# A change to a kernel

A Trainium2 kernel in raw Bass. Each change is traced through the code before it is run; then its result is given, and at the end why.

## The inputs

The reference program's inputs, by name, type and shape:

~~~text
x: float32 [8192, 128]
adj: int32 [8192, 8192]
L1_gnn_W: float32 [128, 128]
L1_gnn_a: float32 [256, 1]
L2_gnn_W: float32 [128, 128]
L2_gnn_a: float32 [256, 1]
L3_gnn_W: float32 [128, 128]
L3_gnn_a: float32 [256]
~~~

## The kernel

This version passes the check below. Parts that the changes do not touch are left out, as marked.

~~~python
from contextlib import ExitStack
import concourse.bass as bass
from concourse import mybir
F32 = mybir.dt.float32
BF16 = mybir.dt.bfloat16
FP8 = mybir.dt.float8e4
I32 = mybir.dt.int32
U32 = mybir.dt.uint32
U8 = mybir.dt.uint8
U16 = mybir.dt.uint16
ALU = mybir.AluOpType
ACT = mybir.ActivationFunctionType
AXX = mybir.AxisListType.X
P = 128
N = 8192
F = 128
T = N // P
WORD = 16
WPG = P // WORD
COLS = 2 * WPG
NW = N // WORD
EXPONENT = 0x7F800000
TOP_BIT = 2.0 ** WORD
MORE = 8
DEEP = 4
SLOTS = 24
SIZES = (12, 3, 2, 2, 5)
GROUPS = len(SIZES)
FIRST = [sum(SIZES[:g]) for g in range(GROUPS)]
SURE = 2
HALF = SLOTS // 2
LATER = 2
SRT = (SLOTS + 7) // 8 * 8
CI = 512
NC = N // CI
TC = CI // P
# ... lines 37 to 40 left out
PW = N // PIECES
# ... lines 42 to 56 left out
S = N // W
# ... lines 58 to 72 left out
def hold(eng, sem, value):
    eng.wait_ge(sem, value)
    if not isinstance(value, int):
        eng.sem_inc(SPARE[0], 1)
# ... lines 77 to 91 left out
class Steps:
    def __init__(self, eng, sem, base=0):
        self.eng, self.sem, self.base, self.n = eng, sem, base, 0
    def did(self, ins):
        self.n += 1
        ins.then_inc(self.sem, 1)
    def settle(self):
        if self.base + self.n > 0:
            self.eng.wait_ge(self.sem, self.base + self.n)
    def do(self, ins):
        self.did(ins)
        self.settle()
# ... lines 104 to 110 left out
    def did(self, ins):
        self.n += 1
        ins.then_inc(self.sem, 1)
    def settle(self):
        n, self.n = self.n, 0
        self.wait(n)
    def do(self, ins):
        self.did(ins)
        self.settle()
# ... lines 120 to 127 left out
    def did(self, ins):
        self.n += 1
        ins.then_inc(self.sem, 1)
    def settle(self):
        n, self.n = self.n, 0
        self.wait(n)
    def do(self, ins):
        self.did(ins)
        self.settle()
def neighbour_max(nc, x, adj, mask_t, x_ext, nm, deg, consts, constants):
    ident_b, ident, powers, code_no, firsts, row_no, sel, found, due, stats = consts
    nohas = found
    with ExitStack() as ctx:
        sb = lambda n, s, d: ctx.enter_context(nc.sbuf_tensor(n, s, d))
        sem = SEMS[0]
        adjb = sb("adjb", [P, PIECES, PW], I32)
        stage = sb("stage", [P, 2, T, CI], FP8)
        lone = sb("lone", [P, 2, 2, CI], FP8)
        top = sb("top", [P, 2, CI], F32)
        merged = sb("merged", [P, CI], F32)
        ring = sb("ring", [P, SLOTS, F], F32)
        xs = sb("xs", [P, 3, T, F], BF16)
        codes = sb("codes", [P, NW], F32)
        opens = sb("opens", [P, T, WPG], F32)
        top_bit = sb("top_bit", [P, 1], F32)
        keys = sb("keys", [P, NW + (DEEP - 1) * MORE], F32)
        many = sb("many", [P, MORE], F32)
# ... lines 155 to 162 stand in the diff
        need = sb("need", [P, 2, 4], BF16)
        need_i = sb("need_i", [1, 2, 4], I32)
        missed = sb("missed", [P, 1], F32)
        missed_all = sb("missed_all", [P, 1], F32)
        flag = sb("flag", [P, 1], I32)
        ones = sb("ones", [P, 1], BF16)
        tp = [ctx.enter_context(nc.psum_tensor(f"tp{i}", [P, TRB, P], BF16)) for i in range(2)]
        tally = ctx.enter_context(nc.psum_tensor("tally", [P, T, COLS], F32))
        first_ps = ctx.enter_context(nc.psum_tensor("first_ps", [P, 2, CI], F32))
        sums = ctx.enter_context(nc.psum_tensor("sums", [P, 2, CI], F32))
        cnt, code_ps, before = tally[:, :, COLS - 1], tally[:, :, 0:WPG], tally[:, :, WPG:COLS - 1]
        spare_sums = tally[:, :, :].rearrange("p t c -> p (t c)")[:, 0:2 * CI].rearrange("p (a n) -> p a n", a=2)
        sums_of = lambda n, lasts: spare_sums if lasts and n > TC * 2 and n % 2 else sums[:, :, :]
        turned_ps = tp[1][:, :, :].rearrange("p a b -> p (a b)").bitcast(F32)
        need_ps = tp[1][0:1, 0, 0:8].bitcast(F32)
        high = keys[:, 0:NW]
        low_half = adjb[:, :, :].bitcast(BF16).rearrange("p h (n two) -> p h n two", two=2)[:, :, :, 0]
        constants_on_pool, constants_on_vector, again = constants(merged)
        x_in = [sem(f"x_in{k}") for k in range(XQ)]
        sel_made = sem("sel_made")
        x_copied = sem("x_copied")
# ... lines 184 to 188 left out
        low_in = sem("low_in")
# ... lines 190 to 199 left out
        need_made = sem("need_made")
# ... lines 201 to 210 left out
        idx_ready = sem("idx_ready")
        upper_free = sem("upper_free")
        lower_free = sem("lower_free")
        rest_free = sem("rest_free")
        gathered = sem("gathered")
        blanked = sem("blanked")
        rest_ready = sem("rest_ready")
# ... lines 218 to 226 left out
        lim = xs[:, :, :, :].rearrange("p k t f -> p (k t f)").bitcast(F32)[:, 0:N]
        FJ = 32
        xb = stage[:, 0, :, :].rearrange("p a b -> p (a b)").bitcast(F32)[:, 0:FJ * F]
        fb_rows = stage[:, 1, :, :].rearrange("p a b -> p (a b)").bitcast(I32)
# ... lines 231 to 233 left out
        bn = keys[:, 0:6 * T].rearrange("p (t s) -> p t s", s=6)
        @block.sync
        def _(sp):
            for h in range(PIECES):
                sp.dma_start(adjb[:, h, :], adj[0:P, h * PW:(h + 1) * PW]).then_inc(adj_in[h], 16)
            def rows(t):
                for h in range(PIECES):
                    hold(sp, transposed, (t - 1) * 8 + (h + 1) * HT)
                    sp.dma_start(adjb[:, h, :], adj[bass.ds(t * P, P), h * PW:(h + 1) * PW]).then_inc(adj_in[h], 16)
            for t in range(1, TC):
                for k in SPLIT_BEHIND[t]:
                    quarter = slice(k * T // XQ, (k + 1) * T // XQ)
                    sp.dma_start(nm[:, quarter, :], x.rearrange("(t p) f -> p t f", p=P)[:, quarter, :]).then_inc(x_in[k], 16)
# ... lines 247 to 249 left out
            sp.wait_ge(transposed, T * 8)
            sp.dma_start(x_again, x.rearrange("(t p) f -> p t f", p=P)).then_inc(x_back, 16)
            sp.wait_ge(flag_ready, 1)
            more = sp.value_load(flag[0:1, 0:1], min_val=0, max_val=1)
            with sp.If(more != 0):
                with sp.Fori(0, T) as t:
                    hold(sp, fb_adj_used, t + 1)
                    sp.dma_start(fb_rows, adj[bass.ds(t * P, P), :]).then_inc(fb_adj, 16)
                    with sp.Fori(0, N // FJ) as s:
                        hold(sp, fb_step, (t * (N // FJ) + s) * 3 + 1)
                        sp.dma_start(
                            xb, x[bass.ds(s * FJ, FJ), :].rearrange("j f -> (j f)").partition_broadcast(P),
                        ).then_inc(fb_x, 16)
        @block.gpsimd
# ... lines 264 to 270 stand in the diff
            sel_steps.do(nc.gpsimd.memset(sel[:, :, :], 0.0))
            for k in range(3):
                rows = range(3 * k, (3, 6, 7)[k])
# ... lines 274 to 280 stand in the diff
            pool.sem_inc(blanked, 1)
            for free in (upper_free, lower_free, rest_free):
                pool.sem_inc(free, 1)
            def gather(k, first, number, done):
                for s in range(first, first + number):
                    pool.indirect_dma_start(ring[:, s, :], None, x_ext,
                                            bass.IndirectOffsetOnAxis(ap=idx[:, k, s:s + 1], axis=0)).then_inc(done, 16)
            def report():
                extra.wait(0)
                blanks.wait(0)
                pool.sem_inc(rest_ready, 1)
            def tile(t, k, paced=True):
                def follow(part):
                    if paced:
                        hold(pool, transposed, t * 8 + LATER * 8 + part)
                hold(pool, idx_ready, t + 1)
# ... lines 297 to 305 left out
                hold(pool, rest_free, t + 1)
                gather(k, FIRST[1], SIZES[1], low_in)
                pool.reg_add(extra.reg, extra.reg, 16 * SIZES[1])
                hold(pool, need_in, t + 1)
                for g in range(SURE, GROUPS):
                    rows = pool.value_load(need_i[0:1, k, g - SURE:g - SURE + 1], min_val=0, max_val=P)
                    with pool.If(rows != 0):
                        gather(k, FIRST[g], SIZES[g], low_in)
                        pool.reg_add(extra.reg, extra.reg, 16 * SIZES[g])
                    with pool.If(rows == 0):
                        nc.gpsimd.memset(ring[:, FIRST[g]:FIRST[g] + SIZES[g], :], -BIG).then_inc(blanked, 1)
# ... lines 317 to 324 left out
            for quad in range(NC - 1):
                at = slice(quad * TC, (quad + 1) * TC)
                pool.wait_ge(rows_step, quad + 1)
                nc.gpsimd.tensor_tensor(out=nm[:, at, :], in0=nm[:, at, :], in1=x_again[:, at, :], op=ALU.add).then_inc(x_added, 1)
            pool.wait_ge(missed_ready, 1)
            nc.gpsimd.partition_all_reduce(missed_all[:, :], missed[:, :], P, bass.bass_isa.ReduceOp.max).then_inc(missed_shared, 1)
        @block.scalar
        def _(act):
# ... lines 333 to 337 left out
            def phase(t, q, k, turn=True, needs=True, pairs=None, quad=None):
                if 1 <= t <= T:
                    act.wait_ge(counted, t)
                    nc.scalar.activation(opens[:, :, 1:WPG], before, ACT.Relu, bias=top_bit[:, 0:1], scale=-TOP_BIT).then_inc(opens_made, 1)
# ... lines 342 to 377 left out
        def _(pe):
# ... lines 379 to 387 left out
            def rows_in_need(s, k, turns):
                hold(pe, evacuated, (s + 2) * 8 + 2 if turns else T * 8 + 2)
                hold(pe, need_made, s + 1)
                nc.tensor.matmul(need_ps, ones[:, :], need[:, k % 2, :], start=True, stop=True).then_inc(need_summed, 1)
# ... lines 392 to 412 left out
            def turn_top(quad):
                hold(pe, top_merged, quad + 1)
                for k in range(TC):
                    last = nc.tensor.transpose(turned_ps[:, k * P:(k + 1) * P], merged[:, k * P:(k + 1) * P], ident[:, :])
# ... lines 417 to 463 left out
                        phase((it * 2 + q) * TC + k, q, k, quad=it * 2 + q - 1)
            for k in range(TC):
                phase(T + k, 0, k, turns=False, needs=k < 2, quad=NC - 1)
            turn_top(NC - 1)
        @block.vector
        def _(dve):
            constants_on_vector(dve)
            dve.sem_inc(sums_used, 1)
            dve.sem_inc(cnt_used, 1)
            steps = Steps(dve, dve_step)
            side = Steps(dve, side_step)
            tree = Steps(dve, ring_step)
            nc.vector.memset(top[:, 0, 0:F], -BIG).then_inc(low_ready, 1)
# ... lines 477 to 482 stand in the diff
                dve.wait_ge(x_in[i], 16)
                for k in range(3):
                    nc.vector.tensor_copy(xs[:, k, at, :], nm[:, at, :]).then_inc(split, 1)
                    dve.wait_ge(split, 5 * i + 2 * k + 1)
                    if k < 2:
                        nc.vector.tensor_tensor(out=nm[:, at, :], in0=nm[:, at, :], in1=xs[:, k, at, :], op=ALU.subtract).then_inc(split, 1)
                        dve.wait_ge(split, 5 * i + 2 * k + 2)
            def pair(p, n, lasts):
                sums = sums_of(n, lasts)
                if lasts and n > TC * 2:
                    hold(dve, sums_used, p + 1)
                hold(dve, sums_ready, p + 1)
                if n == 0:
                    nc.vector.tensor_copy(top[:, :, :], sums).then_inc(sums_used, 1)
                else:
                    nc.vector.tensor_tensor(out=top[:, :, :], in0=top[:, :, :], in1=sums, op=ALU.max).then_inc(sums_used, 1)
            def larger(to, first, second, number):
                tree.settle()
                return nc.vector.tensor_tensor(out=ring[:, to:to + number, :], in0=ring[:, first:first + number, :],
                                               in1=ring[:, second:second + number, :], op=ALU.max)
            def into(s, first, second):
                tree.settle()
                one = lambda i: nm[:, bass.ds(s, 1), :] if i is None else ring[:, i:i + 1, :]
                return nc.vector.tensor_tensor(out=nm[:, bass.ds(s, 1), :], in0=one(first), in1=one(second), op=ALU.max)
            def merge(quad):
                hold(dve, sums_used, (quad + 1) * (T // 2) + 1)
                nc.vector.tensor_tensor(out=merged[:, :], in0=top[:, 0, :], in1=top[:, 1, :], op=ALU.max).then_inc(top_merged, 1)
            def take_top(quad):
                hold(dve, top_turned, quad + 1)
                tiles = nm[:, bass.ds(quad * TC, TC), :].rearrange("p k f -> p (k f)")
                nc.vector.tensor_tensor(out=tiles, in0=tiles, in1=turned_ps, op=ALU.max).then_inc(top_used, 1)
            rows_done = Steps(dve, rows_step)
            def lowest_of(quad):
                at = slice(quad * TC, (quad + 1) * TC)
                rows_done.did(nc.vector.tensor_reduce(lowest[:, at], nm[:, at, :], axis=AXX, op=ALU.min))
            def between(n):
# ... lines 519 to 525 stand in the diff
                rows_done.settle()
                dve.wait_ge(x_added, NC - 1)
                for t in range(T):
                    rows_done.did(nc.vector.bn_stats(bn[:, t, :], nm[:, t, :]))
                rows_done.settle()
                for t in range(T):
                    rows_done.did(nc.vector.bn_aggr(stats[:, t, :], bn[:, t, :]))
                rows_done.settle()
            def phase(t, k, extracts=True, finishes=True, quad=None, tops=True):
                s = t - 1
                old = t - 3
                h = HALF
                tops = tops and quad is not None and k == 0
                def bits(ap):
                    return ap.bitcast(I32)
# ... lines 541 to 549 left out
                if finishes:
                    hold(dve, gathered, (old + 1) * 16 * SIZES[0])
                    larger(0, 0, h // 2, h // 2).then_inc(upper_free, 1)
                if extracts:
                    hold(dve, counted, s + 1)
                    hold(dve, opens_made, s + 1)
                    steps.did(nc.vector.tensor_tensor(out=bits(by_group(high)), in0=bits(code_ps), in1=bits(opens[:, :, :]), op=ALU.bitwise_and))
                    side.did(nc.vector.tensor_scalar(junk, cnt, -1.0, 0.0, ALU.add, ALU.max))
                    side.did(nc.vector.tensor_reduce(deg[:, bass.ds(s, 1)], cnt, axis=AXX, op=ALU.add))
# ... lines 559 to 563 left out
                if finishes:
                    hold(dve, upper_free, old + 2)
                    tree.did(larger(0, 0, h // 4, h // 4))
                if finishes:
                    tree.did(larger(0, 0, 1, 1))
                if extracts:
                    side.settle()
                    side.did(nc.vector.tensor_reduce(due[:, bass.ds(s, 1)], junk, axis=AXX, op=ALU.add))
                step(1)
                if extracts:
                    steps.settle()
                    side.settle()
                    nc.vector.tensor_tensor(out=by_group(x), in0=code_ps, in1=by_group(high), op=ALU.subtract).then_inc(cnt_used, 1)
                if finishes:
                    into(old, 0, 2).then_inc(lower_free, 1)
                if extracts:
                    hold(dve, cnt_used, s + 2)
                    steps.do(nc.vector.tensor_scalar(bits(high), bits(x), EXPONENT, None, ALU.bitwise_and))
                    steps.did(nc.vector.tensor_tensor(out=x, in0=x, in1=high, op=ALU.subtract))
                step(2)
# ... lines 584 to 624 stand in the diff
                step(5)
                for r in range(1, SRT // 8):
                    if extracts:
                        steps.settle()
                        steps.did(nc.vector.match_replace(out=keys[:, :], in_to_replace=srt[:, 8 * r - 8:8 * r], in_values=keys[:, :], imm_value=0.0))
                        steps.settle()
                        steps.did(nc.vector.max(out=srt[:, 8 * r:8 * r + 8], in_=keys[:, :]))
# ... lines 632 to 643 stand in the diff
                    nc.vector.scalar_tensor_tensor(out=idx[:, (k + 1) % 2, :], in0=pad[:, :], scalar=row_no[:, 0:1], in1=base[:, :], op0=ALU.max, op1=ALU.min).then_inc(idx_ready, 1)
            for t in range(1, TC):
                phase(t, t, finishes=t >= 3)
                for i in SPLIT_BEHIND[t]:
                    split_quarter(i)
            dve.wait_ge(low_in, 16)
            for k in range(TC):
                phase(TC + k, k, quad=0, tops=False)
            for quad in range(2, NC):
                for k in range(TC):
                    phase(quad * TC + k, k, quad=quad - 1)
            for k in range(TC):
                phase(T + k, k, extracts=k < 1, finishes=k < 3, quad=NC - 1)
            merge(NC - 1)
            take_top(NC - 1)
# ... lines 659 to 664 stand in the diff
            dve.wait_ge(x_back, 16)
            last = slice(T - TC, T)
            rows_done.did(nc.vector.tensor_tensor(out=nm[:, last, :], in0=nm[:, last, :], in1=x_again[:, last, :], op=ALU.add))
            steps.do(nc.vector.scalar_tensor_tensor(out=lowest, in0=lowest, scalar=0.0, in1=deg[:, :], op0=ALU.is_le, op1=ALU.mult))
            steps.do(nc.vector.tensor_scalar(lowest, lowest, 1.0, None, ALU.min))
            steps.do(nc.vector.tensor_tensor(out=due[:, :], in0=due[:, :], in1=lowest, op=ALU.max))
            nc.vector.tensor_reduce(missed[:, :], due[:, :], axis=AXX, op=ALU.max).then_inc(missed_ready, 1)
            steps.do(nc.vector.tensor_scalar(nohas[:, :], deg[:, :], 0.0, None, ALU.is_equal))
            row_statistics()
            dve.wait_ge(flag_ready, 1)
            for q in range(2):
                dve.wait_ge(stage_out[q], NC // 2 * STORES * 16)
            more = dve.value_load(flag[0:1, 0:1], min_val=0, max_val=1)
            with dve.If(more != 0):
                dve.sem_inc(fb_adj_used, 1)
                dve.sem_inc(fb_step, 1)
                chunks = N // FJ
                with dve.Fori(0, T) as t:
                    hold(dve, fb_adj, (t + 1) * 16)
                    nc.vector.tensor_scalar(lim, fb_rows, 0.0, 2.0, ALU.not_equal, ALU.mult).then_inc(nm_done, 1)
                    hold(dve, nm_done, t * 3 + 1)
                    nc.vector.tensor_scalar(lim, lim, -1.0, BIG, ALU.add, ALU.mult).then_inc(nm_done, 1)
                    nc.vector.memset(ring[:, 0, :], -BIG).then_inc(nm_done, 1)
                    hold(dve, nm_done, t * 3 + 3)
                    with dve.Fori(0, chunks) as s:
                        n = (t * chunks + s) * 3 + 1
                        hold(dve, fb_x, (t * chunks + s + 1) * 16)
                        nc.vector.tensor_tensor(
                            out=tmp.rearrange("p (j f) -> p j f", f=F), in0=xb.rearrange("p (j f) -> p j f", f=F),
                            in1=lim[:, bass.ds(s * FJ, FJ)].unsqueeze(2).to_broadcast([P, FJ, F]), op=ALU.min).then_inc(fb_step, 1)
                        hold(dve, fb_step, n + 1)
                        nc.vector.tensor_reduce(ring[:, 1, :], tmp.rearrange("p (j f) -> p f j", f=F), axis=AXX, op=ALU.max).then_inc(fb_step, 1)
                        hold(dve, fb_step, n + 2)
                        nc.vector.tensor_tensor(out=ring[:, 0, :], in0=ring[:, 0, :], in1=ring[:, 1, :], op=ALU.max).then_inc(fb_step, 1)
                        hold(dve, fb_step, n + 3)
                    nc.vector.tensor_copy(nm[:, bass.ds(t, 1), :].rearrange("p o f -> p (o f)"), ring[:, 0, :]).then_inc(fb_adj_used, 1)
                    hold(dve, fb_adj_used, t + 2)
                rows_done.did(nc.vector.tensor_scalar(lowest, nohas[:, :], -1.0, 1.0, ALU.mult, ALU.add))
                rows_done.settle()
                rows_done.did(nc.vector.tensor_tensor(out=nm[:, :, :], in0=nm[:, :, :], in1=lowest.unsqueeze(2).to_broadcast([P, T, F]), op=ALU.mult))
                rows_done.settle()
                rows_done.did(nc.vector.tensor_tensor(out=nm[:, :, :], in0=nm[:, :, :], in1=x_again, op=ALU.add))
                row_statistics()
def threshold_layer(nc, W1, a_src, a_dst, mask_t, xt_rows, X, stats, rstd, ident, sel):
    with ExitStack() as ctx:
        sb = lambda n, s, d: ctx.enter_context(nc.sbuf_tensor(f"{n}_1", s, d))
# ... lines 711 to 734 left out
        def load(sp, to, into, n):
            c, i = n // ML, n % ML
            src = mask_t[c * H:(c + 1) * H, :, i * MT * CI:(i + 1) * MT * CI].rearrange("h p n -> p h n")
            sp.dma_start(to[:, n % 2, :, :, :].rearrange("p h t n -> p h (t n)").bitcast(U8), src).then_inc(into[n % 2], 16)
        with ExitStack() as pctx:
            psb = lambda n, s: pctx.enter_context(nc.sbuf_tensor(f"{n}_1", s, F32))
            XT, WT, A3, U3, sdh = psb("XT", [P, N]), psb("WT", [P, F]), psb("A3", [P, 3]), psb("U3", [P, 3]), psb("sdh", [P, T, 3])
            B, rest, dm, nb, v = psb("B", [P, T]), psb("rest", [P, T]), psb("dm", [P, 1]), psb("nb", [P, 3]), psb("v", [P, T])
# ... lines 743 to 763 left out
            def _(pool):
                pool.wait_ge(dm_sb, 1)
                nc.gpsimd.partition_all_reduce(D[:, :], dm[:, :], P, bass.bass_isa.ReduceOp.max).then_inc(d_all, 1)
# ... lines 767 to 804 left out
            def _(act):
                nc.scalar.preload_act_table_set(LN_EXP)
                act.wait_ge(eps_made, 1)
                nc.scalar.activation(rstd[:, :], stats[:, :, 1], ACT.Ln, bias=epsc[:, 0:1]).then_inc(rstd_made, 1)
# ... lines 809 to 819 left out
            def _(dve):
                s = Steps(dve, step)
                def normalise(g):
                    for t in range(g * NORM, (g + 1) * NORM):
                        last = nc.vector.tensor_scalar(X[:, t, :], X[:, t, :], stats[:, t, 0:1], rstd[:, t:t + 1], ALU.subtract, ALU.mult)
# ... lines 825 to 840 left out
                nc.vector.tensor_reduce(dm[:, :], sdh[:, :, 1], axis=AXX, op=ALU.max).then_inc(dm_sb, 1)
                s.did(nc.vector.tensor_copy(scol[:, :], sdh[:, :, 0]))
                s.did(nc.vector.tensor_scalar(nd[:, :], sdh[:, :, 1], -1.0, None, ALU.mult))
                s.did(nc.vector.tensor_scalar(v[:, :], sdh[:, :, 2], 0.0, None, ALU.not_equal))
                dve.wait_ge(d_all, 1)
                for k, r in enumerate((-0.8, -0.2, -1.0)):
                    s.did(nc.vector.tensor_scalar(nb[:, k:k + 1], D[:, 0:1], r, None, ALU.mult))
                s.did(nc.vector.tensor_scalar(zcol[:, :], sdh[:, :, 0], D[:, 0:1], 0.0, ALU.add, ALU.max))
# ... lines 849 to 851 left out
                s.did(nc.vector.tensor_scalar(ndd[:, :], sdh[:, :, 1], D[:, 0:1], -1.0, ALU.subtract, ALU.mult))
                s.did(nc.vector.tensor_scalar(km[:, :, 6], v[:, :], SCALE, None, ALU.mult))
                dve.wait_ge(egb, 2)
                s.did(nc.vector.tensor_tensor(out=G[:, :], in0=G[:, :], in1=v[:, :], op=ALU.mult))
                s.do(nc.vector.tensor_tensor(out=B[:, :], in0=B[:, :], in1=v[:, :], op=ALU.mult))
                for src, to, first, times in ((B, kg, 0, SCALE), (G, km, 3, 1.0)):
                    s.do(nc.vector.tensor_scalar(rest[:, :], src[:, :], times, None, ALU.mult))
# ... lines 859 to 863 left out
                s.do(nc.vector.tensor_scalar(kg[:, :, 3:6], km[:, :, 3:6], -SCALE, None, ALU.mult))
# ... lines 865 to 921 left out
        def _(pool):
            for c in range(S):
# ... lines 924 to 928 left out
                nc.gpsimd.tensor_tensor(out=den[:, :], in0=den3[:, :, 1], in1=qcol[:, col], op=ALU.mult).then_inc(den_made, 1)
                pool.wait_ge(den_made, 2 * c + 1)
                nc.gpsimd.tensor_tensor(out=den[:, :], in0=den[:, :], in1=den3[:, :, 0], op=ALU.add).then_inc(den_made, 1)
# ... lines 932 to 934 left out
                nc.gpsimd.tensor_tensor(out=over[:, :], in0=logs[:, :], in1=zcol[:, col], op=ALU.add).then_inc(limit_step, 1)
                pool.wait_ge(limit_step, 2 * c + 1)
                nc.gpsimd.tensor_scalar(over[:, :], over[:, :], 0.0, 4.0, ALU.min, ALU.mult).then_inc(limit_step, 1)
                pool.wait_ge(limit_step, 2 * c + 2)
                nc.gpsimd.tensor_tensor(out=limit[:, :], in0=over[:, :], in1=logs[:, :], op=ALU.add).then_inc(limit_made, 1)
        @block.tensor
        def _(pe):
            def row_terms(c):
                if c > 0:
                    pe.wait_ge(th_done, c)
                for k in range(KC):
                    t = c * KC + k
                    last = nc.tensor.transpose(row_ps[:, k // TC, k % TC * P:(k % TC + 1) * P], scol[:, t:t + 1].to_broadcast([P, P]), ident[:, :])
# ... lines 948 to 972 left out
            def turn_limits(c):
                pe.wait_ge(limit_made, c + 1)
                pe.wait_ge(den_taken, c + 1)
                for k in range(KC):
                    last = nc.tensor.transpose(row_ps[:, k // TC, k % TC * P:(k % TC + 1) * P], limit[:, k:k + 1].to_broadcast([P, P]), ident[:, :])
# ... lines 978 to 1123 left out
        def _(dve):
            steps = Steps(dve, rest_step)
            def masked(to, m):
                return nc.vector.scalar_tensor_tensor(out=to, in0=to, scalar=SHIFT, in1=m, op0=ALU.logical_shift_right, op1=ALU.bitwise_and)
            words = lambda ap: ap.rearrange("p h i n -> p h (i n)").bitcast(I32)
# ... lines 1129 to 1155 left out
            def weigh(i):
                at = slice(i * GXP, (i + 1) * GXP)
                nc.vector.tensor_tensor(out=GX[:, at, :], in0=X[:, at, :], in1=G[:, at].unsqueeze(2).to_broadcast([P, GXP, F]), op=ALU.mult).then_inc(gx_made, 1)
            def ratio_of(c, k):
# ... lines 1160 to 1165 left out
                else:
                    dve.wait_ge(ratio_step, 2 * c + 2)
                    nc.vector.tensor_tensor(out=ratio[:, c % 2, :], in0=den3[:, :, 2], in1=safe[:, :], op=ALU.mult).then_inc(ratio_made, 1)
            def post(c):
                dve.wait_ge(post_ps, c + 1)
                dve.wait_ge(ratio_made, c + 1)
                for k in range(KC):
                    nc.vector.scalar_tensor_tensor(out=hp[:, k, :], in0=post_bank[:, k // TC, k % TC * F:(k % TC + 1) * F], scalar=ratio[:, c % 2, k:k + 1],
                                                   in1=hp[:, k, :], op0=ALU.mult, op1=ALU.add).then_inc(post_used, 1)
# ... lines 1175 to 1178 left out
            def rest(c, k):
                xc = X[:, c * KC:(c + 1) * KC, :]
                if k == 0:
                    dve.wait_ge(ex_done, c + 1)
                    steps.did(nc.vector.scalar_tensor_tensor(out=hp[:, :, :], in0=hp[:, :, :], scalar=0.0, in1=ex[:, :, :], op0=ALU.max, op1=ALU.add))
                elif k == 1:
                    steps.settle()
                    nc.vector.scalar_tensor_tensor(out=xc, in0=hp[:, :, :], scalar=-1.0, in1=xc, op0=ALU.add, op1=ALU.add).then_inc(rest_done, 1)
# ... lines 1187 to 1190 left out
                else:
                    steps.settle()
                    for i in range(KC):
                        steps.did(nc.vector.bn_aggr(stats[:, c * KC + i, :], bn[:, i, :]))
# ... lines 1195 to 1204 left out
            for c in range(S):
                for j in range(T):
# ... lines 1207 to 1231 left out
                    nc.vector.scalar_tensor_tensor(out=w[:, n % WR1, :, :], in0=qb[:, c % 2, :, :], scalar=E[:, j:j + 1], in1=u[:, n // GT % US, :, j % GT, :],
                                                   op0=ALU.max, op1=ALU.mult).then_inc(w_made, 1)
# ... lines 1234 to 1238 left out
def attention_layer(nc, layer, W, a_src, a_dst, mask_t, X, nohas, stats, rstd, ident, lastrow, row_scores, out=None):
    fresh = layer == 2
    with ExitStack() as ctx:
        sb = lambda n, s, d: ctx.enter_context(nc.sbuf_tensor(f"{n}_{layer}", s, d))
        def sem(n):
            return SEMS[0](f"{n}_{layer}")
        XT = sb("XT", [P, N], F32)
# ... lines 1246 to 1265 left out
        def load_mask(sp, c, b, k):
            src = mask_t[bass.ds(c, 1), :, :].rearrange("c p (t n) -> p (c t) n", n=CI)
            sp.dma_start(m[:, b, k * QJ:(k + 1) * QJ, :].bitcast(U8), src[:, k * QJ:(k + 1) * QJ, :]).then_inc(mask_in[b][k], 16)
        with ExitStack() as pctx:
# ... lines 1270 to 1294 left out
            def _(pool):
                pool.wait_ge(dm_sb, 1)
                nc.gpsimd.partition_all_reduce(D[:, :], dm[:, :], P, bass.bass_isa.ReduceOp.max).then_inc(d_all, 1)
# ... lines 1298 to 1341 left out
            def _(act):
                nc.scalar.preload_act_table_set(LN_EXP)
                if fresh:
                    act.wait_ge(eps_made, 1)
                    nc.scalar.activation(rstd[:, :], stats[:, :, 1], ACT.Ln, bias=epsc[:, 0:1]).then_inc(rstd_made, 1)
# ... lines 1347 to 1357 left out
            def _(dve):
                s = Steps(dve, step)
                def normalise(g):
                    for t in range(g * NORM, (g + 1) * NORM):
                        last = nc.vector.tensor_scalar(X[:, t, :], X[:, t, :], stats[:, t, 0:1], rstd[:, t:t + 1], ALU.subtract, ALU.mult)
# ... lines 1363 to 1375 left out
                nc.vector.tensor_copy(Urep[:, :], U3[:, 0:1].to_broadcast([P, P])).then_inc(u_sb, 1)
# ... lines 1377 to 1383 left out
                s.do(nc.vector.tensor_reduce(zc[:, :], XT[:, :], axis=AXX, op=ALU.add))
                s.do(nc.vector.tensor_scalar(zrep[:, :], zc[:, 0:1].to_broadcast([P, P]), 1.0 / N, None, ALU.mult))
# ... lines 1386 to 1389 left out
                nc.vector.tensor_reduce(dm[:, :], sdh[:, :, 1], axis=AXX, op=ALU.max).then_inc(dm_sb, 1)
                dve.wait_ge(d_all, 1)
                for k, r in enumerate((-0.8, -0.2)):
                    s.did(nc.vector.tensor_scalar(nb[:, k:k + 1], D[:, 0:1], r, None, ALU.mult))
# ... lines 1394 to 1430 left out
        def _(sp):
            def store(c):
                hold(sp, x_normed, (c + 1) * TC)
                col = bass.ds(c * TC, TC)
                sp.dma_start(out.rearrange("(t p) f -> p t f", p=P)[:, col, :], X[:, col, :]).then_inc(out_written, 16)
            def load_rows(c, b):
                sp.dma_start(z[:, b, :], row_scores[bass.ds(c * CI, CI)].partition_broadcast(P)).then_inc(z_in[b], 16)
# ... lines 1438 to 1452 left out
        def _(pool):
            def for_lone(c, b):
                nc.gpsimd.tensor_tensor(out=lone_part[:, b, :, :], in0=mean_w[:, :].unsqueeze(1).to_broadcast([P, TC, F]),
                                        in1=nohas[:, bass.ds(c * TC, TC)].unsqueeze(2).to_broadcast([P, TC, F]), op=ALU.mult).then_inc(lone_made, 1)
# ... lines 1457 to 1463 left out
        def _(pe):
            def row_terms(c):
                nc.tensor.matmul(row_bank[:, :], Urep[:, :], XT[:, bass.ds(c * CI, CI)], start=True, stop=True).then_inc(z_ps, 1)
# ... lines 1467 to 1522 left out
        def _(dve):
# ... lines 1524 to 1529 left out
            def post(c, b):
# ... lines 1531 to 1534 left out
                for k in range(2):
                    s.did(nc.vector.tensor_tensor(out=rd[:, 2 * k:2 * k + 2], in0=hb[k][:, :].rearrange("p (a n) -> p a n", a=2)[:, :, F],
                                                  in1=nohas[:, bass.ds(c * TC + 2 * k, 2)], op=ALU.add))
# ... lines 1538 to 1540 left out
                for k in range(TC):
                    s.did(nc.vector.scalar_tensor_tensor(out=hp[:, k, :], in0=raw[k][:, 0:F], scalar=rd[:, k:k + 1],
                                                         in1=lone_part[:, b, k, :], op0=ALU.mult, op1=ALU.add))
# ... lines 1544 to 1546 left out
            def post_rest(c, b):
# ... lines 1548 to 1551 left out
                s.do(nc.vector.scalar_tensor_tensor(out=hp[:, :, :], in0=hp[:, :, :], scalar=0.0, in1=ex, op0=ALU.max, op1=ALU.add))
                xc = X[:, bass.ds(c * TC, TC), :]
                s.do(nc.vector.scalar_tensor_tensor(out=xc, in0=hp[:, :, :], scalar=-1.0, in1=xc, op0=ALU.add, op1=ALU.add))
                for k in range(TC):
                    last = nc.vector.bn_stats(bn[:, k, :], X[:, bass.ds(c * TC + k, 1), :].rearrange("p o f -> p (o f)"))
# ... lines 1557 to 1559 left out
            def standardise(c):
                hold(dve, rs_made, c * 2 + 2)
                hold(dve, mv_made, (c + 1) * TC)
                for k in range(TC):
                    xk = X[:, bass.ds(c * TC + k, 1), :].rearrange("p o f -> p (o f)")
                    nc.vector.tensor_scalar(xk, xk, mv[:, k, 0:1], rs[:, k:k + 1], ALU.subtract, ALU.mult).then_inc(x_normed, 1)
            def weigh(i):
                at = slice(i * GXP, (i + 1) * GXP)
                nc.vector.tensor_tensor(out=GX[:, at, 0:F - 1], in0=X[:, at, 0:F - 1], in1=G[:, at].unsqueeze(2).to_broadcast([P, GXP, F - 1]), op=ALU.mult).then_inc(gx_made, 1)
                nc.vector.tensor_copy(GX[:, at, F - 1], G[:, at]).then_inc(gx_made, 1)
            def chunk(c, b, first):
# ... lines 1571 to 1574 left out
                for j in range(T):
# ... lines 1576 to 1580 left out
                    nc.vector.scalar_tensor_tensor(out=w[:, j % WR, :], in0=q, scalar=E[:, j:j + 1], in1=m[:, b, j, :],
                                                   op0=ALU.max, op1=ALU.mult).then_inc(w_made, 1)
                    if j == 24 and not first:
                        post(c - 1, 1 - b)
                    if j == 28 and not first:
                        post_rest(c - 1, 1 - b)
                    if j == 38 and not first:
                        standardise(c - 1)
                hold(dve, w_made, (c + 1) * T)
                dve.sem_inc(q_used, 1)
            def end(c, b):
                post(c, b)
                post_rest(c, b)
                standardise(c)
# ... lines 1595 to 1601 stand in the diff
        SPARE[:] = [ctx.enter_context(nc.semaphore("spare"))]
        sb = lambda n, s, d: ctx.enter_context(nc.sbuf_tensor(n, s, d))
        X = sb("X", [P, T, F], F32)
        ident = sb("ident", [P, P], F32)
        lastrow = sb("lastrow", [P, P], F32)
        deg = sb("deg", [P, T], F32)
        nohas = sb("nohas", [P, T], F32)
        stats = sb("stats", [P, T, 2], F32)
        rstd = sb("rstd", [P, T], F32)
        sel = sb("sel", [P, 3, 1], F32)
        with Phase(nc), ExitStack() as c0:
            sb0 = lambda n, s, d: c0.enter_context(nc.sbuf_tensor(n, s, d))
            ident_b = sb0("ident_b", [P, P], BF16)
            powers = sb0("powers", [P, COLS], BF16)
            code_no = sb0("code_no", [P, NW], I32)
            firsts = sb0("firsts", [P, P], BF16)
            row_no = sb0("row_no", [P, 1], F32)
            def constants(temporary):
                power_i = temporary[:, 0:WPG].bitcast(I32)
                earlier = temporary[:, WPG:2 * WPG - 1]
                row_i = temporary[:, 2 * WPG - 1:2 * WPG].bitcast(I32)
                firsts_f = temporary[:, 2 * WPG:2 * WPG + P].rearrange("p (w b) -> p w b", b=WORD)
                made, used, again = (SEMS[0](n) for n in ("made", "used", "again"))
                def constants_on_pool(pool):
                    s = Steps(pool, made)
                    s.do(nc.gpsimd.memset(ident[:, :], 0.0))
                    s.do(nc.gpsimd.affine_select(out=ident[:, :], in_=ident[:, :], compare_op=ALU.not_equal, fill=1.0, base=0, pattern=[[-1, P]], channel_multiplier=1))
                    s.do(nc.gpsimd.memset(lastrow[:, :], 0.0))
                    s.do(nc.gpsimd.affine_select(out=lastrow[:, :], in_=lastrow[:, :], compare_op=ALU.not_equal, fill=1.0, base=-(P - 1), pattern=[[0, P]], channel_multiplier=1))
                    s.do(nc.gpsimd.iota(power_i[:, :], pattern=[[-WORD, WPG]], base=127, channel_multiplier=1))
                    pool.wait_ge(used, 2)
                    power_f = power_i[:, :].bitcast(F32)
                    s.do(nc.gpsimd.affine_select(out=power_f, in_=power_f, compare_op=ALU.is_ge, fill=0.0, base=0, pattern=[[-WORD, WPG]], channel_multiplier=1))
                    s.do(nc.gpsimd.affine_select(out=power_f, in_=power_f, compare_op=ALU.is_ge, fill=0.0, base=WORD - 1, pattern=[[WORD, WPG]], channel_multiplier=-1))
                    s.do(nc.gpsimd.iota(code_no[:, :], pattern=[[1, NW]], base=0, channel_multiplier=0))
                    s.do(nc.gpsimd.memset(earlier[:, :], 1.0))
                    s.do(nc.gpsimd.affine_select(out=earlier[:, :], in_=earlier[:, :], compare_op=ALU.is_ge, fill=0.0, base=WORD - 1, pattern=[[WORD, WPG - 1]], channel_multiplier=-1))
                    s.do(nc.gpsimd.memset(firsts_f[:, :, :], -1.0))
                    for op, fill, base, pattern, sign in (
                            (ALU.is_ge, 0.0, -1, [[-WORD, WPG], [-1, WORD]], 1),
                            (ALU.is_ge, 0.0, WORD - 1, [[WORD, WPG], [0, WORD]], -1),
                            (ALU.is_ge, -1.0, 0, [[-WORD, WPG], [0, WORD]], 1),
                            (ALU.not_equal, 1.0, 0, [[-WORD, WPG], [-1, WORD]], 1)):
                        s.do(nc.gpsimd.affine_select(out=firsts_f[:, :, :], in_=firsts_f[:, :, :], compare_op=op, fill=fill, base=base, pattern=pattern, channel_multiplier=sign))
                    s.do(nc.gpsimd.iota(row_i[:, :], pattern=[[0, 1]], base=0, channel_multiplier=1))
                def constants_on_vector(dve):
                    dve.wait_ge(made, 5)
                    nc.vector.tensor_copy(ident_b[:, :], ident[:, :]).then_inc(used, 1)
                    nc.vector.tensor_scalar(power_i[:, :], power_i[:, :], 23, None, ALU.logical_shift_left).then_inc(used, 1)
                    dve.wait_ge(made, 7)
                    nc.vector.tensor_scalar(powers[:, 0:WPG], power_i[:, :].bitcast(F32), 2.0, None, ALU.mult).then_inc(again, 1)
                    nc.vector.memset(powers[:, COLS - 1:COLS], 1.0).then_inc(again, 1)
                    dve.wait_ge(made, 10)
                    nc.vector.tensor_copy(powers[:, WPG:COLS - 1], earlier[:, :]).then_inc(again, 1)
                    dve.wait_ge(made, 15)
                    nc.vector.tensor_copy(firsts[:, :], firsts_f[:, :, :].rearrange("p w b -> p (w b)")).then_inc(again, 1)
                    dve.wait_ge(made, 16)
                    nc.vector.tensor_copy(row_no[:, :], row_i[:, :]).then_inc(again, 1)
                    dve.wait_ge(again, 5)
                return constants_on_pool, constants_on_vector, again
            neighbour_max(nc, x, adj, mask_t, x_ext, X, deg, (ident_b, ident, powers, code_no, firsts, row_no, sel, nohas, rstd, stats), constants)
        with Phase(nc):
            threshold_layer(nc, W1, a1[0:F, :], a1[F:2 * F, :], mask_t, xt_rows, X, stats, rstd, ident, sel)
        with Phase(nc):
            attention_layer(nc, 2, W2, a2[0:F, :], a2[F:2 * F, :], mask_t, X, nohas, stats, rstd, ident, lastrow, row_scores[0, :])
        with Phase(nc):
            attention_layer(nc, 3, W3, a3[F:2 * F, :], a3[0:F, :], mask_t, X, nohas, stats, rstd, ident, lastrow, row_scores[1, :], out)
_INS = ["x", "adj", "L1_gnn_W", "L1_gnn_a", "L2_gnn_W", "L2_gnn_a", "L3_gnn_W", "L3_gnn_a"]
def kernel(**inputs):
# ... lines 1671 to 1675 left out
    for name in _INS:
# ... lines 1677 to 1680 left out
        args.append(nc.dram_tensor(f"in_{name}", a.shape, mybir.dt.from_np(a.dtype), kind="ExternalInput").ap())
    out = nc.dram_tensor("out", (N, F), F32, kind="ExternalOutput").ap()
# ... lines 1683 to 1685 left out
~~~

## The check

Each version is built for the chip and then run in the instruction-level simulator with its race detector on. The run must end, and the outputs must be finite and agree with the reference within bounds. A version can fail by a data race, a semaphore race, a deadlock, NaN or inf, wrong values, a read of memory that it has not written, or a refusal by the build. The simulator fills memory that was never written with NaN and refuses most reads of bytes that still belong to an earlier tile.

## Change 1, to the kernel above

~~~diff
--- before.py
+++ after.py
@@ -155,8 +155,11 @@
         many_no = sb("many_no", [P, MORE], I32)
         many_high = sb("many_high", [P, DEEP - 1, MORE], F32)
         srt = sb("srt", [P, SRT], F32)
-        bit = stats[:, 0:SRT, 1].bitcast(I32)
         base = sb("base", [P, SRT], I32)
+        four = sb("four", [P, SRT], I32)
+        top_bits = sb("top_bits", [P, SRT], F32)
+        exponents = sb("exponents", [P, MORE], I32)
+        rest_max = merged[:, 0:F]
         pad = sb("pad", [P, SRT], F32)
         junk = stats[:, :, 0]
         idx = sb("idx", [P, 2, SRT], U32)
@@ -264,7 +267,9 @@
         def _(pool):
             constants_on_pool(pool)
             pool.wait_ge(adj_in[PIECES - 1], 16)
-            pool.dma_start(x_ext[P:P + N, :], x).then_inc(x_copied, 16)
+            blocks = lambda ap: ap.rearrange("(a two p) f -> a two p f", two=2, p=P)
+            for odd in range(2):
+                pool.dma_start(blocks(x_ext[N:2 * N, :])[:, 1 - odd], blocks(x)[:, odd]).then_inc(x_copied, 16)
             pool.wait_ge(low_ready, 1)
             pool.dma_start(x_ext[0:P, :], top[:, 0, 0:F]).then_inc(low_in, 16)
             sel_steps = Steps(pool, sel_made)
@@ -274,7 +279,7 @@
                 for at in range(0, P, 32):
                     for r in rows:
                         sel_steps.do(nc.gpsimd.affine_select(out=sel[:, k, :], in_=sel[:, k, :], compare_op=ALU.not_equal, fill=1.0, base=-(at + r), pattern=[[0, 1]], channel_multiplier=1))
-            pool.wait_ge(x_copied, 16)
+            pool.wait_ge(x_copied, 32)
             pool.wait_ge(low_in, 16)
             blanks = Tally(pool, blanked, 1)
             extra = Tally(pool, low_in, 16)
@@ -477,6 +482,9 @@
             steps.do(nc.vector.memset(ones[:, :], 1.0))
             steps.do(nc.vector.memset(opens[:, :, :], TOP_BIT))
             nc.vector.memset(top_bit[:, :], TOP_BIT).then_inc(opens_free, 1)
+            steps.do(nc.vector.memset(four[:, :], 4))
+            steps.do(nc.vector.memset(top_bits[:, :], TOP_BIT))
+            steps.do(nc.vector.memset(exponents[:, :], EXPONENT))
             steps.do(nc.vector.memset(need[:, :, :], 0.0))
             def split_quarter(i):
                 at = slice(i * T // XQ, (i + 1) * T // XQ)
@@ -519,7 +527,7 @@
                 if n == LOWEST_AT:
                     dve.wait_ge(top_used, NC - 1)
                     dve.wait_ge(lower_free, T - TC + 1)
-                    dve.wait_ge(rest_free, T - TC + 1)
+                    tree.settle()
                 if LOWEST_AT <= n < LOWEST_AT + NC - 1:
                     lowest_of(n - LOWEST_AT)
             def row_statistics():
@@ -584,41 +592,36 @@
                 if extracts:
                     steps.settle()
                     steps.did(nc.vector.tensor_tensor(out=bits(x), in0=bits(x), in1=code_no[:, :], op=ALU.bitwise_or))
-                    side.did(nc.vector.tensor_tensor(out=bits(high), in0=bits(high), in1=code_no[:, :], op=ALU.bitwise_or))
+                    side.did(nc.vector.scalar_tensor_tensor(out=bits(high), in0=bits(high), scalar=NW, in1=code_no[:, :], op0=ALU.bitwise_or, op1=ALU.bitwise_or))
                     steps.settle()
                     steps.did(nc.vector.max(out=y, in_=x))
                 step(3)
                 if extracts:
                     steps.settle()
                     steps.did(nc.vector.tensor_scalar(many_no[:, :], bits(y), NW - 1, None, ALU.bitwise_and))
-                if finishes:
-                    hold(dve, rest_ready, old + 2)
-                    tree.did(larger(h, h, h + h // 2, h // 2))
                 if extracts:
                     steps.settle()
                     steps.did(nc.vector.tensor_tensor(out=bits(y), in0=bits(y), in1=many_no[:, :], op=ALU.bitwise_xor))
                 if finishes:
-                    tree.did(larger(h, h, h + h // 4, h // 4))
+                    hold(dve, rest_ready, old + 2)
+                    nc.vector.tensor_reduce(rest_max, ring[:, h:2 * h, :].rearrange("p s f -> p f s"), axis=AXX, op=ALU.max).then_inc(rest_free, 1)
                 for d in range(DEEP - 1):
                     if extracts:
                         steps.settle()
-                        steps.did(nc.vector.tensor_scalar(bits(many_high[:, d, :]), bits(y), EXPONENT, None, ALU.bitwise_and))
+                        steps.did(nc.vector.tensor_tensor(out=bits(many_high[:, d, :]), in0=bits(y), in1=exponents[:, :], op=ALU.bitwise_and))
                     if d == 0:
                         step(4)
-                    if finishes and d == 1:
-                        tree.did(larger(h, h, h + 1, 1))
-                    if finishes and d == 2:
-                        tree.did(larger(h, h, h + 2, 1))
                     if extracts:
                         steps.settle()
                         if d + 1 < DEEP - 1:
                             steps.did(nc.vector.tensor_tensor(out=y, in0=y, in1=many_high[:, d, :], op=ALU.subtract))
-                        side.did(nc.vector.tensor_tensor(out=bits(keys[:, NW + d * MORE:NW + (d + 1) * MORE]), in0=bits(many_high[:, d, :]), in1=many_no[:, :], op=ALU.bitwise_or))
                 if finishes:
-                    tree.settle()
                     hold(dve, lower_free, old + 2)
-                    into(old, None, h).then_inc(rest_free, 1)
+                    hold(dve, rest_free, old + 2)
+                    tree.did(nc.vector.tensor_tensor(out=nm[:, bass.ds(old, 1), :].rearrange("p o f -> p (o f)"), in0=nm[:, bass.ds(old, 1), :].rearrange("p o f -> p (o f)"), in1=rest_max, op=ALU.max))
                 if extracts:
+                    later = keys[:, NW:NW + (DEEP - 1) * MORE].rearrange("p (d n) -> p d n", n=MORE)
+                    steps.did(nc.vector.scalar_tensor_tensor(out=bits(later), in0=bits(many_high[:, :, :]), scalar=NW, in1=many_no[:, :].unsqueeze(1).to_broadcast([P, DEEP - 1, MORE]), op0=ALU.bitwise_or, op1=ALU.bitwise_or))
                     side.settle()
                     steps.settle()
                     steps.did(nc.vector.max(out=srt[:, 0:8], in_=keys[:, :]))
@@ -632,12 +635,11 @@
                     step(5 + r)
                 if extracts:
                     steps.settle()
-                    steps.did(nc.vector.tensor_scalar(bit, bits(srt[:, :]), 23, None, ALU.logical_shift_right))
-                    steps.did(nc.vector.tensor_scalar(base[:, :], bits(srt[:, :]), NW - 1, 4, ALU.bitwise_and, ALU.logical_shift_left))
-                    side.did(nc.vector.tensor_scalar(pad[:, :], srt[:, :], 1.0, TOP_BIT, ALU.is_ge, ALU.mult))
+                    steps.did(nc.vector.scalar_tensor_tensor(out=base[:, :], in0=bits(srt[:, :]), scalar=2 * NW - 1, in1=four[:, :], op0=ALU.bitwise_and, op1=ALU.logical_shift_left))
+                    side.did(nc.vector.scalar_tensor_tensor(out=pad[:, :], in0=srt[:, :], scalar=1.0, in1=top_bits[:, :], op0=ALU.is_ge, op1=ALU.mult))
+                    nc.vector.tensor_scalar(need[:, (k + 1) % 2, 0:GROUPS - SURE], srt[:, FIRST[SURE]:FIRST[-1] + 1:SIZES[SURE]], 1.0, None, ALU.is_ge).then_inc(need_made, 1)
                     steps.settle()
-                    steps.did(nc.vector.tensor_tensor(out=base[:, :], in0=base[:, :], in1=bit, op=ALU.add))
-                    nc.vector.tensor_scalar(need[:, (k + 1) % 2, 0:GROUPS - SURE], srt[:, FIRST[SURE]:FIRST[-1] + 1:SIZES[SURE]], 1.0, None, ALU.is_ge).then_inc(need_made, 1)
+                    steps.did(nc.vector.scalar_tensor_tensor(out=base[:, :], in0=bits(srt[:, :]), scalar=23, in1=base[:, :], op0=ALU.logical_shift_right, op1=ALU.bitwise_xor))
                     side.settle()
                     side.did(nc.vector.tensor_reduce(found[:, bass.ds(s, 1)], pad[:, 0:SLOTS], axis=AXX, op=ALU.add))
                     steps.settle()
@@ -659,6 +661,7 @@
             dve.wait_ge(top_used, NC)
             steps.settle()
             side.settle()
+            tree.settle()
             steps.did(nc.vector.scalar_tensor_tensor(out=due[:, :], in0=due[:, :], scalar=TOP_BIT, in1=found[:, :], op0=ALU.mult, op1=ALU.not_equal))
             lowest_of(NC - 1)
             rows_done.settle()
@@ -1595,7 +1598,7 @@
             written_out(chunk, end)
 def program(nc, x, adj, W1, a1, W2, a2, W3, a3, out):
     mask_t = nc.dram_tensor("mask_t", [NC, P, T * CI], U8, kind="Internal").ap()
-    x_ext = nc.dram_tensor("x_ext", [N + P, F], F32, kind="Internal").ap()
+    x_ext = nc.dram_tensor("x_ext", [2 * N, F], F32, kind="Internal").ap()
     xt_rows = nc.dram_tensor("xt_rows", [P, N], F32, kind="Internal").ap()
     row_scores = nc.dram_tensor("row_scores", [2, N], F32, kind="Internal").ap()
     with ExitStack() as ctx:
~~~

### Trace

1. Hunks in order.
 - Allocations: `bit` goes; `four` (96 B per partition), `top_bits` (96 B) and `exponents` (32 B) come; `rest_max = merged[:, 0:F]` aliases `merged`.
 - Pool: x is copied into `x_ext[N:2 * N]` by two DMAs with 128-row blocks swapped; the `x_copied` wait goes from 16 to 32.
 - Vector start: three memsets on `steps`.
 - `between`: the `rest_free` wait becomes `tree.settle()`.
 - `phase`: high keys get bit `NW`; the upper ring half is reduced by one `tensor_reduce` into `rest_max` (inc `rest_free`), then folded into `nm` under `tree`; the later keys are made in one instruction.
 - Index: `base` comes from two `scalar_tensor_tensor`; `need` moves up.
 - The tail gains a `tree.settle()`; `x_ext` becomes `[2 * N, F]`.

2. Does the new index name the right row? `power_i` is 127+p-16g shifted by 23, then doubled, so a neighbour at bit b of word w has exponent field 128+b, b in 0..15. Its key now carries 512|w. `base` is `(bits & 1023) << 4` = 8192+16w. The xor with `bits >> 23` = 128+b fills the four empty low bits and flips bit 7. For r = 16w+b the result is 8192 + (r xor 128). For r=0 that is 8320; for r=130, 8194; for r=8191, 16383-128 = 16255. The copy `blocks(x_ext[N:2 * N])[:, 1 - odd]` from `blocks(x)[:, odd]` puts block 0 at rows 8320..8447 and block 1 at 8192..8319. They match, and all 64 blocks are written.

3. Empty slots: could an index reach rows 128..8191, which nobody writes? An empty key is the denormal 512|w, giving base 8192+16w, or 0.0 after `match_replace`, giving base 0. `pad` is 0, so `idx` is min(max(0, row_no), base): row_no in the first case, 0 in the second. Both lie in `x_ext[0:P]`, filled from `top` with -BIG. A valid slot has pad 65536 and returns base, at most 16383, exact in fp32 and inside 2N rows.

4. Does bit 512 collide with mantissa bits? `high` holds only an exponent when the OR runs, and x has already been reduced by `high`. `many_high` is likewise exponent only. x itself still takes only `code_no`, as before, and `many_no` masks with 511. No collision.

5. Operand legality. The integer `scalar_tensor_tensor` uses two bit-vector operations with an immediate, the form that `masked` already uses (`logical_shift_right`, `bitwise_and`). The Trainium skill's page on DVE scalar operands says such immediates are raw 32-bit patterns and streams pass unconverted, so 512, 1023 and 23 act as written. `four` holds integer 4 as the shift tensor, and shift first-operand order is (in0 op0 scalar) op1 in1. `memset(exponents, EXPONENT)` asks for 2139095040 = 255·2^23, exact in fp32 and below 2^31, so a detour through float gives the same int32. All sources are SBUF. Shapes: `later` [P,3,8], `many_high` [P,3,8], `many_no` broadcast to [P,3,8].

6. Order inside the extraction. d=0,1,2: each `many_high[:, d, :]` is followed by `steps.settle()`; at d=2 the settle waits for the last one. `later` is issued after that, then `side.settle()` covers the high OR and `steps.settle()` covers `later`, before `max` reads `keys`. The trip through the old per-d `side.did` is simply gone; `Steps` counts dynamically, so no constant is stale in the printed lines.

7. The index tail. `base` (steps), `pad` (side) and `need` all follow the settle on `srt`. `need` reads 15, 17, 19, three columns, as GROUPS-SURE. `steps.settle()` then precedes the in-place xor; `side.settle()` precedes the `found` reduce; a further `steps.settle()` precedes `idx`. Moving `need` up passes no wait on another engine, only a settle on this one.

8. Upper ring half. Pool's first `rest_free` increment gives 1; the reduce for old=0 makes 2, and `hold(dve, rest_free, old + 2)` needs 2; for old=63, 65. The reduce waits `rest_ready` at old+2, as the tree did, and covers slots 12..23. Pool's `hold(pool, rest_free, t + 1)` for tile 1 waits 2, reached when the ring has been read. Earlier the release came after `into`; now sooner, and nothing reads ring 12..23 afterwards. No new cycle: the reduce's own wait is the one on `rest_ready` that the tree had.

9. `nm` row: `into(old, 0, 2)` writes and increments `lower_free`; the `hold` at old+2 precedes the fold. The fold is counted in `tree`, so `between`'s `tree.settle()` covers the tiles `lowest_of` reads. After phase T+2 (old=63), `take_top(NC - 1)` reads tile 63 with no settle in the printed lines. However `merge` is issued after the fold on the strict-FIFO vector queue, and `top_turned` follows `top_merged` through PE, so its wait covers the fold.

10. `rest_max` shares `merged`. Constants: `dve.wait_ge(again, 5)` finishes those users, Pool's last `made` being 16 before. `merge(quad)` writes all 512 columns, PE transposes them in `turn_top`, and `take_top` waits `top_turned`. The question is whether a reduce falls between `merge` and `take_top`, or a `merge` between the reduce and the fold. At the end both are called back to back after the last fold, so that trip is safe. In phases with `tops`, the calls sit in left-out lines 541-549 or 559-563. If `take_top` comes by step(3), the reduce is ordered behind PE's read; if later, PE's read of columns 0..127 races the reduce. The printed lines do not settle this.

11. Correction to step 6's scope: absolute waits on `dve_step` in left-out lines cannot be checked. In the printed lines only `Steps` itself waits on it. Likewise the only printed wait on `x_copied` is Pool's, at 32 for two increments of 16.

12. Space: 224 B are added; the total cannot be formed.

13. Weighing: the index arithmetic, the copy, the semaphores and the operand forms close. The riskiest new access is the write of `merged[:, 0:F]` beside PE's transposes; what closes it is `hold(dve, top_turned, quad + 1)` in `take_top`, provided it is issued before the reduce. No printed line shows a fault. The forecast is a pass, with a data race on `merged` as the main alternative.

Verdict before the run: it passes the check (chance of passing: 73 in 100).

### Result

The version was refused by the build.

~~~text
AssertionError: ran out of SBUF while allocating tensor need_i (dt.int32[1, 2, 4]); need 32B, have 16B (base=229328, top=229344)
  line 1686, in kernel: program(nc, *args, out)
  line 1665, in program: neighbour_max(nc, x, adj, mask_t, x_ext, X, deg, (ident_b, ident, powers, code_no, firsts, row_no, sel, nohas, rstd, stats), constants)
  line 167, in neighbour_max: need_i = sb("need_i", [1, 2, 4], I32)
  line 141, in <lambda>: sb = lambda n, s, d: ctx.enter_context(nc.sbuf_tensor(n, s, d))
~~~

## Trying a fix

The allocator stops at `need_i`: its two rows of four int32 need 32 B, and 229344 - 229328 = 16 B are left. Change 1 put three tensors before it: `four` and `top_bits`, 24 words or 96 B each, and `exponents`, 32 B. Dropping `bit` frees nothing, as it was a view of `stats`. Without these 224 B the base would be 229104. Sixteen bytes are missing here, and `missed`, `missed_all`, `flag` and `ones` still follow. A repair must free room for all of them and keep the merged instructions. `four` and `top_bits` hold one value each, so a column apiece in one 8 B tensor, broadcast along the slots, gives back 184 B before any rounding. That is the largest saving among the new tensors, and `exponents` can stay.

~~~diff
--- before.py
+++ after.py
@@ -157,6 +157,7 @@
         srt = sb("srt", [P, SRT], F32)
         base = sb("base", [P, SRT], I32)
-        four = sb("four", [P, SRT], I32)
-        top_bits = sb("top_bits", [P, SRT], F32)
+        fixed = sb("fixed", [P, 2], I32)
+        four = fixed[:, 0:1]
+        top_bits = fixed[:, 1:2].bitcast(F32)
         exponents = sb("exponents", [P, MORE], I32)
         rest_max = merged[:, 0:F]
@@ -636,6 +637,6 @@
                 if extracts:
                     steps.settle()
-                    steps.did(nc.vector.scalar_tensor_tensor(out=base[:, :], in0=bits(srt[:, :]), scalar=2 * NW - 1, in1=four[:, :], op0=ALU.bitwise_and, op1=ALU.logical_shift_left))
-                    side.did(nc.vector.scalar_tensor_tensor(out=pad[:, :], in0=srt[:, :], scalar=1.0, in1=top_bits[:, :], op0=ALU.is_ge, op1=ALU.mult))
+                    steps.did(nc.vector.scalar_tensor_tensor(out=base[:, :], in0=bits(srt[:, :]), scalar=2 * NW - 1, in1=four[:, 0:1].to_broadcast([P, SRT]), op0=ALU.bitwise_and, op1=ALU.logical_shift_left))
+                    side.did(nc.vector.scalar_tensor_tensor(out=pad[:, :], in0=srt[:, :], scalar=1.0, in1=top_bits[:, 0:1].to_broadcast([P, SRT]), op0=ALU.is_ge, op1=ALU.mult))
                     nc.vector.tensor_scalar(need[:, (k + 1) % 2, 0:GROUPS - SURE], srt[:, FIRST[SURE]:FIRST[-1] + 1:SIZES[SURE]], 1.0, None, ALU.is_ge).then_inc(need_made, 1)
                     steps.settle()
~~~

Before any rounding the base at `need_i` falls to 229144, leaving 200 B for its 32 B and the four small tensors after it. Both columns are still written under `steps.do`, so the later reads are ordered, and each broadcast supplies the same value to all 24 slots. The remaining risk is what the build hid: the write of `merged[:, 0:F]` beside the transposes, whose order rests on left-out lines. A pass is likelier than not. Chance of passing: 77 in 100.

The patched version passed the check.

The run confirms that the 184 B given back before any rounding are enough for `need_i` and for the four tensors after it. It also reported no race on `merged`; the patched version was not run on a chip. The patch cures the shortage and adds no wait. It gives up only the full-width constants, keeping every merged instruction of the change. `exponents`, also one value, could become a broadcast column in the same way.

## Why change 1 failed

A tensor must fit below `top`; that rule comes from the message, and the build applies it at each allocation. Before the change, ignoring any padding, 240 B were free at this point, and `need_i` with the four tensors behind it takes 46 B, so the earlier kernel fits. No program exists from the refused version.

The trace in hindsight. Step 12 went wrong: "224 B are added; the total cannot be formed." The 224 B is right, but a total of the printed shapes could be formed. Every tensor that `program` and `neighbour_max` allocate ahead of `need_i` has a printed shape; `adjb` is 32768 B whatever PIECES is. The allocations in `program` sum to 37680 B and those of `neighbour_max` through `need` to 175060 B, together 212740 B.

With the 16 KiB DMA scratch that the Trainium skill's SBUF page subtracts from 224 KiB, 229124 of 229376 B are taken and 46 B are still to come. A raw margin of 206 B, less than the growth itself, called for ranking a build refusal high. Step 13 instead named the write of `merged` as the riskiest access and a data race as the main alternative, and did not rank space at all. The message shows a further 204 B below the base and 32 B above `top` that the printed shapes do not account for; these turn the margin into a shortfall.

The sharing of `merged` that steps 10 and 13 held open as a possible race stands in the patched version too, with `rest_max` unchanged. That version passed, so no race was reported there, though the lines that place `merge` and `take_top` among the phases are not printed. The index arithmetic of steps 2 and 3 holds, and the patched version keeps it.

To carry over. When a change adds even a few hundred bytes of SBUF tensors to a kernel with large buffers, add up every printed shape plus the 16 KiB scratch before dismissing space. A small positive margin from such a sum does not prove a fit: here the message shows 236 B gone beyond the printed shapes. A constant allocated at full width, where a `[P, 1]` column could be broadcast, deserves the first look.
